# A change to a kernel

A Trainium2 kernel in raw Bass. Each change is traced through the code before it is run; then its result is given, and at the end why.

## The inputs

From the reference program:

~~~python
kernel_name = 'mk_seq_preln_d1_jaxref_r8_f879c2'
~~~

The reference program's inputs, by name, type and shape:

~~~text
L0_attn_x: float32 [8, 512, 128]
L0_attn_w_qkv: float32 [384, 128]
L0_attn_w_proj: float32 [128, 128]
L0_attn_q_norm_w: float32 [8]
L0_attn_k_norm_w: float32 [8]
L0_ffn_signatures_raw: float32 [64, 128]
L0_ffn_knot_values: float32 [8]
L0_ffn_temperature: float32 [1]
L0_ffn_compress_w1: float32 [128, 32]
L0_ffn_compress_b1: float32 [32]
L0_ffn_compress_w2: float32 [32, 2]
L0_ffn_compress_b2: float32 [2]
L0_ffn_spline_w1: float32 [64, 2, 16]
L0_ffn_spline_b1: float32 [64, 16]
L0_ffn_spline_w2: float32 [64, 16, 1]
L0_ffn_spline_b2: float32 [64, 1]
L0_ffn_directions: float32 [64, 128]
L0_ffn_norm_gamma: float32 [128]
L0_ffn_norm_beta: float32 [128]
L0_ffn_output_scale: float32 [1]
~~~

## The kernel

This version passes the check below. Parts that the changes do not touch are left out, as marked.

~~~python
from contextlib import ExitStack
import numpy as np
import concourse.bass as bass
from concourse import mybir
F32 = mybir.dt.float32
BF16 = mybir.dt.bfloat16
ALU = mybir.AluOpType
ACT = mybir.ActivationFunctionType
AX = mybir.AxisListType
P = 128
B, T, D = 8, 512, 128
H, HD = 16, 8
TT = T // P
NT = B * TT
NQ = H // 4
NP = 3
ROWS = 6 * HD
SROWS = ROWS + NP
Q_PARTS = (0, 0, 0, 1, 1, 2)
K_PARTS = (0, 1, 2, 0, 1, 0)
SLOTS = 5
SW = 1024
VW = 32
NTILE, TPC, NCL = 64, 8, 8
GRID, COMP, KNOTS = 16, 32, 8
NSC = NCL + NTILE + COMP
NG = TT * NCL
LINKS = 23
TABW = 4 * GRID + 1 + D
EPS_LN, EPS_RMS = 1e-5, 1e-6
SCALE = HD ** -0.5
THETA = 32.0
BIG = 3.0e38
MASKED = -1.0e30
SAFE = 70.0
GROUPS = ((0, 4), (4, 7), (7, 8))
SPLINED = ((0, 4), (4, 6), (6, 8))
CHUNKS = ((0, 2), (2, 4), (4, 6), (6, 8))
C_ID = 0
C_MASK = C_ID + P
C_COS = C_MASK + P
C_SIN = C_COS + TT * HD
C_STEP = C_SIN + TT * HD
C_J = C_STEP + KNOTS
C_PREF = C_J + KNOTS
C_EPS = C_PREF + 8
NCONST = C_EPS + 2
V_QW = 0
V_KW = V_QW + HD
V_KNOT = V_KW + HD
V_TEMP = V_KNOT + KNOTS
# ... lines 52 to 54 left out
V_GAM = V_B2 + 2
V_BET = V_GAM + D
V_OS = V_BET + D
NVEC = V_OS + 1
def unit_of(kb, c):
    hh, gg = c // 2, c % 2
    if kb == 0:
        return 3 * gg, 512 * hh
    if kb == 2:
        return 2, 512 * hh + 256 * gg
    return 3 * gg + 1, 512 * hh + (384 if kb == 3 else 0)
def build(nc, x_d, wqkv_d, wproj_d, sig_d, cw1_d, tab_d, vec_d, const_d, out_d):
    with ExitStack() as ctx:
        def sb(name, shape, dt=F32):
            return ctx.enter_context(nc.sbuf_tensor(name, shape, dt))
        def psum(name, shape):
            return ctx.enter_context(nc.psum_tensor(name, shape, F32))
        def sem(name):
            return ctx.enter_context(nc.semaphore(name))
# ... lines 74 to 143 left out
        scratch = nc.dram_tensor("stacks", [B, 2, H, HD, 6, T], BF16, kind="Internal").ap()
# ... lines 145 to 185 left out
        def over_batches(eng, body):
            for b in range(2):
                body(b)
            with eng.Fori(2, B - 3) as b:
                body(b)
            for b in range(B - 3, B):
                body(b)
        def either(eng, main):
            eng.wait_ge(beyond_ready, 1)
            far = eng.value_load(beyond[0:1, 0:1], min_val=0, max_val=1)
            with eng.If(far > 0):
                main(True)
            with eng.Else():
                main(False)
        def tiles_of(batches):
            return slice(batches[0] * TT, batches[1] * TT)
        def place(b):
            return b if isinstance(b, int) else 2
        def later(i, n):
            return i >= n if isinstance(i, int) else True
        def norm_bank(i):
            return psS[:, 0, 512 * i:512 * i + 512] if isinstance(i, int) and i < 2 else psA[:, :]
        def projection_bank(i, t):
            return (psA[:, :], psC[:, :], psO[:, 0], psO[:, 1])[t] if isinstance(i, int) and i < 2 else psA[:, :]
        def heads_bank(i, qk):
            if isinstance(i, int) and i == 0:
                return psS[:, 1, 512 * qk:512 * qk + 512]
            return psC[:, :] if isinstance(i, int) and i == 1 and qk == 1 else psA[:, :]
# ... lines 214 to 227 left out
            def store_parts(i):
                for qk in range(2):
                    sp.wait_ge(parts_done, i * 2 + (qk + 1))
                    rows = scratch[i, qk].rearrange("h d r t -> (h d) r t")
                    for first, n in ((0, 3), (3, 2), (5, 1)):
                        if qk == 0:
                            src = parts[:, 0, Q_PARTS[first]].unsqueeze(1).broadcast_to([P, n, T])
                        else:
                            src = parts[:, 1, K_PARTS[first]:K_PARTS[first] + n, :]
                        sp.dma_start(rows[:, first:first + n, :], src).then_inc(scr_done, 16)
            def load_stack(i, j):
                if later(i, 1):
                    sp.wait_ge(s_ready, (i - 1) * (NQ * SLOTS) + (j + 1) * SLOTS)
                for qk, st in ((0, stq), (1, stk)):
                    for hh in range(2):
                        h = 4 * j + 2 * hh
                        sp.dma_start(st[64 * hh:64 * hh + ROWS, j],
                                     scratch[i, qk, h:h + 2].rearrange("g d r t -> (d r) g t"))\
                          .then_inc(stack_in[j], 16)
            def load_stacks(i):
                sp.wait_ge(scr_done, (i + 1) * (6 * 16))
                for j in range(NQ):
                    load_stack(i, j)
# ... lines 251 to 254 left out
            def body(b):
                k = place(b)
                if k < B - 1:
                    load_stacks(b + 1)
                if k < B - 2:
                    store_parts(b + 2)
# ... lines 261 to 271 left out
            def transposes(dst, srcs):
                for t, s in enumerate(srcs):
                    ins = nc.tensor.transpose(dst[:, t * P:(t + 1) * P], s, ident)
                return ins
            def norm_transposed(i):
                pe.wait_ge(xn_ready, i + 1)
                if later(i, 2):
                    pe.wait_ge(rest_done, 2 * i)
                transposes(norm_bank(i), [xn[:, t, :] for t in range(TT)]).then_inc(t1_done, 1)
            def project(i, t):
                if t == 0:
                    pe.wait_ge(xnT_done, i + 1)
                if isinstance(i, int) and i < 2:
                    if i == 1:
                        pe.wait_ge(z_copied, t + 1)
                elif t > 0:
                    pe.wait_ge(z_copied, i * TT + t)
                nc.tensor.matmul(projection_bank(i, t)[:, 0:3 * D], xnT[:, t * P:(t + 1) * P], wqkv[:, :],
                                 start=True, stop=True).then_inc(z_done, 1)
            def qk_transposed(i, qk):
                if qk == 0:
                    pe.wait_ge(qkr_done, i + 1)
                    if later(i, 1):
                        pe.wait_ge(z_copied, (i + 1) * TT)
                    if later(i, 4):
                        pe.wait_ge(got_copied, 2 * i - 6)
                elif later(i, 2):
                    pe.wait_ge(rest_done, 2 * i + 1)
                transposes(heads_bank(i, qk), [qkr[:, t, qk, :] for t in range(TT)]).then_inc(kt_done, 1)
# ... lines 301 to 358 left out
            def quad_transposed(b, j, free, value):
                n = b * NQ + j
                pe.wait_ge(o_copied, n + 1)
                pe.wait_ge(free, value)
                transposes(psC, [oT[:, j % 2, t * P:(t + 1) * P] for t in range(TT)]).then_inc(ot_done, 1)
            def heads_transposed(i):
                pe.wait_ge(on_done, (i + 1) * NQ)
                transposes(psC, [on[:, t, :] for t in range(TT)]).then_inc(op_done, 1)
            def output_projection(i):
                pe.wait_ge(onT_done, i + 1)
                for t in range(TT):
                    ins = nc.tensor.matmul(psC[:, t * D:(t + 1) * D], turned[:, t * P:(t + 1) * P], wproj[:, :],
                                           start=True, stop=True)
                ins.then_inc(pr_done, 1)
            def router_transposed(i, free, value):
                pe.wait_ge(xf1_ready, i + 1)
                pe.wait_ge(free, value)
                transposes(psC, [xf1[:, t, :] for t in range(TT)]).then_inc(xt_done, 1)
            def router_scores(i):
                if isinstance(i, int) and i == 0:
                    pe.wait_ge(wsc_ready, 1)
                pe.wait_ge(xfT_done, i + 1)
                for t in range(TT):
                    ins = nc.tensor.matmul(psC[:, t * NSC:(t + 1) * NSC], turned[:, t * P:(t + 1) * P], wsc[:, :],
                                           start=True, stop=True)
                ins.then_inc(sc_done, 1)
            def hot_transposed(i):
                pe.wait_ge(hot_ready, i + 1)
                if isinstance(i, int) and i >= B - 4:
                    pe.wait_ge(rest_done, 2 * B)
                else:
                    pe.wait_ge(z_copied, (i + 5) * TT)
                if later(i, 1):
                    pe.wait_ge(got_copied, 2 * i)
                transposes(psA, [hot[:, 2 * u:2 * u + 2, :].rearrange("p t n -> p (t n)") for u in range(2)])\
                    .then_inc(hot_done, 1)
            def gather(i, a, bank=psA):
                if a == 0:
                    pe.wait_ge(hotT_ready, i + 1)
                elif bank is psA:
                    pe.wait_ge(got_copied, 2 * i + 1)
                else:
                    pe.wait_ge(sc_copied, B)
                half = slice(NTILE * a, NTILE * (a + 1))
                for u in range(2):
                    ins = nc.tensor.matmul(bank[:, u * 256:u * 256 + TABW], hotT[half, u * P:(u + 1) * P], tab[half, :],
                                           start=True, stop=True)
                ins.then_inc(got_done, 1)
# ... lines 407 to 451 left out
            def last_ones():
                i = B - 1
                quad_transposed(i, 3, on_done, B * NQ - 1)
                heads_transposed(i)
                output_projection(i)
                router_transposed(i, x1_done, B)
                router_scores(i)
                hot_transposed(i - 1)
                gather(i - 1, 0)
                gather(i - 1, 1)
                hot_transposed(i)
                gather(i, 0)
                gather(i, 1, psC)
            pe.wait_ge(const_in, 16)
            pe.wait_ge(w_in, 7 * 16)
            norm_transposed(0)
            for t in range(TT):
                project(0, t)
            norm_transposed(1)
            qk_transposed(0, 0)
            qk_transposed(0, 1)
            for t in range(TT):
                project(1, t)
            qk_transposed(1, 0)
            qk_transposed(1, 1)
            pe.wait_ge(masks_ready, 1)
            pe.wait_ge(rest_done, 2)
            pe.wait_ge(zeros_ready, 2)
            def main(exact):
                if exact:
                    maxima(0, 0)
                for s in range(SLOTS):
                    scores(0, 0, s)
                over_batches(pe, lambda b: body(b, exact))
            either(pe, main)
            last_ones()
        @block.scalar
        def _(act):
            def exp_tables():
                nc.scalar.preload_act_table_set("natural_log_exp_and_others")
            def tanh_tables():
                nc.scalar.preload_act_table_set("exp_and_others")
            exp_tables()
            def rsqrt_start(out, tmp, in_, scale, eps, log_sem, done_sem, i):
                nc.scalar.activation(tmp, in_, ACT.Ln, bias=eps, scale=scale).then_inc(log_sem, 1)
                act.wait_ge(log_sem, i + 1)
                nc.scalar.activation(out, tmp, ACT.Exp, scale=-0.5).then_inc(done_sem, 1)
            def norm1(i):
                act.wait_ge(mv1, i + 1)
                rsqrt_start(lnr[:, 1, :], lnr[:, 0, :], mv[:, :, 1], 1.0, eps_ln, ln1, r01, i)
            def norm2(i):
                act.wait_ge(mv2, i + 1)
                rsqrt_start(lnrb[:, 1, :], lnrb[:, 0, :], mvb[:, :, 1], 1.0, eps_ln, ln2, r02, i)
            def norm_heads(i):
                act.wait_ge(ss_done, 2 * i + 2)
                rsqrt_start(rr[:, 1, :], rr[:, 5, :], rr[:, 0, :], 1.0 / HD, eps_rms, lnq, rq0, i)
            def copy_projected(i, t):
                act.wait_ge(z_done, i * TT + (t + 1))
                if t == 0 and later(i, 1):
                    act.wait_ge(zn_done, i)
                    act.wait_ge(v_moved, i)
                bank = projection_bank(i, t)
                nc.scalar.activation(zqk[:, t, :], bank[:, 0:2 * D], ACT.Copy)
                nc.scalar.activation(vtok[:, 0, t, :], bank[:, 2 * D:3 * D], ACT.Copy).then_inc(z_copied, 1)
            def exponentials(b, j, s):
                g = b * (NQ * SLOTS) + (j * SLOTS + s)
                act.wait_ge(s_ready, g + 1)
                if s == 0 and later(b * NQ + j, 2):
                    act.wait_ge(pv_done, b * NQ + (j - 1))
                nc.scalar.activation(pt[:, j % 2, s * SW:(s + 1) * SW], psS[:, (j * SLOTS + s) % 2, :],
                                     ACT.Exp).then_inc(exp_done, 1)
            def copy_heads(i):
                act.wait_ge(op_done, i + 1)
                nc.scalar.activation(turned[:, :], psC[:, :], ACT.Copy).then_inc(onT_done, 1)
            def copy_router(i):
                act.wait_ge(xt_done, i + 1)
                nc.scalar.activation(turned[:, :], psC[:, :], ACT.Copy).then_inc(xfT_done, 1)
            def gate_exp(i, r):
                if r == 0:
                    act.wait_ge(sc_copied, i + 1)
                    if later(i, 1):
                        act.wait_ge(u7_ready, 2 * i)
                    nc.scalar.activation(ex[:, :].rearrange("p (t c) -> p t c", c=NCL), sc[:, :, 0:NCL], ACT.Exp,
                                         scale=nrt[:, 0:1]).then_inc(ex_done, 1)
                else:
                    act.wait_ge(sel_ready, i + 1)
                    nc.scalar.activation(ex[:, :], sel[:, :], ACT.Exp, scale=nrt[:, 0:1]).then_inc(ex_done, 1)
            def copy_hot(i):
                act.wait_ge(hot_done, i + 1)
                nc.scalar.activation(hotT[:, :], psA[:, 0:2 * P], ACT.Copy).then_inc(hotT_ready, 1)
            def copy_got(i, a, bank=psA):
                act.wait_ge(got_done, 2 * i + (a + 1))
                src = bank[:, :].rearrange("p (t n) -> p t n", t=2)
                nc.scalar.activation(got[:, i, a:TT:2, :], src[:, :, 0:TABW], ACT.Copy).then_inc(got_copied, 1)
            def gelu(g):
                c = tiles_of(GROUPS[g])
                act.wait_ge(hid_ready, GROUPS[g][1])
                nc.scalar.activation(hidf[:, c, :], hidf[:, c, :], ACT.Gelu).then_inc(gelu_done, 1)
            def tanh(g):
                c = tiles_of(GROUPS[g])
                act.wait_ge(comp_ready, g + 1)
                nc.scalar.activation(comp[:, :, c], comp[:, :, c], ACT.Tanh).then_inc(tanh_done, 1)
            def last_norm(k):
                c = tiles_of(CHUNKS[k])
                act.wait_ge(mv3, k + 1)
                rsqrt_start(lnrc[:, 1, c], lnrc[:, 0, c], mvc[:, c, 1], 1.0, eps_ln, ln3, r03, k)
            def load_shift(b, j):
                n = b * NQ + j
                act.wait_ge(shift_ready, n + 1)
                for c in range(4):
                    hh, gg = c // 2, c % 2
                    act.dma_start(stq[64 * hh + ROWS:64 * hh + SROWS, j, gg, :], shift[c * NP:(c + 1) * NP, :])\
                       .then_inc(shift_in, 16)
            def body(b, exact):
                k = place(b)
                for s in range(NQ * SLOTS):
                    j = s // SLOTS
                    bb, jj = (b, j + 1) if j < NQ - 1 else (b + 1, 0)
                    if j < NQ - 1 or k < B - 1:
                        if exact and s % SLOTS == 0:
                            load_shift(bb, jj)
                        exponentials(bb, jj, s % SLOTS)
                    if k < B - 2:
                        if s in (3, 5, 7, 9):
                            copy_projected(b + 2, (s - 3) // 2)
                        if s == 11:
                            norm_heads(b + 2)
                    if k < B - 3 and s == 8:
                        norm1(b + 3)
                    if k >= 2:
                        if s == 12:
                            copy_hot(b - 2)
                        if s in (13, 15):
                            copy_got(b - 2, (s - 13) // 2)
                    if k >= 1:
                        if s == 4:
                            copy_heads(b - 1)
                        if s == 7:
                            norm2(b - 1)
                        if s == 11:
                            copy_router(b - 1)
                        if s == 14:
                            gate_exp(b - 1, 0)
                        if s == 19 and k < B - 1:
                            gate_exp(b - 1, 1)
                    if (k, s) == (B - 2, 0):
                        gelu(0)
                        exp_tables()
                    if (k, s) == (B - 2, 18):
                        tanh(0)
                        exp_tables()
                    if (k, s) == (B - 1, 9):
                        last_norm(0)
                    if (k, s) == (B - 1, 14):
                        gelu(1)
                        tanh_tables()
            def last_ones():
                i = B - 1
                tanh(1)
                copy_heads(i)
                gate_exp(i - 1, 1)
                exp_tables()
                norm2(i)
                copy_router(i)
                copy_hot(i - 1)
                gate_exp(i, 0)
                copy_got(i - 1, 0)
                copy_got(i - 1, 1)
                gelu(2)
                tanh_tables()
                gate_exp(i, 1)
                tanh(2)
                exp_tables()
                last_norm(1)
                last_norm(2)
                copy_hot(i)
                copy_got(i, 0)
                copy_got(i, 1, psC)
                last_norm(3)
            act.wait_ge(const_in, 16)
            norm1(0)
            norm1(1)
            for t in range(TT):
                copy_projected(0, t)
            norm_heads(0)
            for t in range(TT):
                copy_projected(1, t)
            norm_heads(1)
            norm1(2)
            def main(exact):
                if exact:
                    load_shift(0, 0)
                for s in range(SLOTS):
                    exponentials(0, 0, s)
                over_batches(act, lambda b: body(b, exact))
            either(act, main)
            last_ones()
        @block.vector
        def _(dve):
            ncv = nc.vector
            prepared = [0]
            def prep(ins):
                prepared[0] += 1
                ins.then_inc(prep_step, 1)
                dve.wait_ge(prep_step, prepared[0])
            def prepare_signatures():
                ncv.tensor_scalar(sg[:, 0], sig[:, :], 0.3, None, ALU.is_gt)
                prep(ncv.tensor_scalar(sg[:, 1], sig[:, :], -0.3, None, ALU.is_lt))
                prep(ncv.tensor_tensor(sg[:, 2], sg[:, 0], sg[:, 1], ALU.subtract))
                prep(ncv.tensor_tensor(sg[:, 0], sg[:, 2], sig[:, :], ALU.subtract))
                prep(ncv.tensor_tensor(wsc[:, NCL:NCL + NTILE], sig[:, :], sg[:, 0], ALU.add))
                tiles = wsc[:, NCL:NCL + NTILE].rearrange("p (c t) -> p t c", t=TPC)
                prep(ncv.tensor_tensor(csum[:, 0], tiles[:, 0], tiles[:, 1], ALU.add))
                for t in range(2, TPC):
                    prep(ncv.tensor_tensor(csum[:, 0], csum[:, 0], tiles[:, t], ALU.add))
                ncv.tensor_scalar(csum[:, 1], csum[:, 0], 0.0, None, ALU.is_gt)
                prep(ncv.tensor_scalar(sg[:, 0, 0:NCL], csum[:, 0], 0.0, None, ALU.is_lt))
                ncv.tensor_tensor(wsc[:, 0:NCL], csum[:, 1], sg[:, 0, 0:NCL], ALU.subtract).then_inc(wsc_ready, 1)
            def prepare_gates():
                prep(ncv.tensor_scalar(nrt[:, 0:1], vec[:, V_TEMP:V_TEMP + 1], 1e-6, None, ALU.add))
                prep(ncv.reciprocal(nrt[:, 1:2], nrt[:, 0:1]))
                ncv.tensor_scalar(nrt[:, 0:1], nrt[:, 1:2], -1.0, None, ALU.mult)
                ncv.tensor_tensor(dk[:, :], vec[:, V_KNOT + 1:V_KNOT + KNOTS], vec[:, V_KNOT:V_KNOT + KNOTS - 1],
                                  ALU.subtract)
                ncv.tensor_reduce(wabs[:, 0:1], vec[:, V_QW:V_QW + HD], axis=AX.X, op=ALU.max,
                                  apply_absolute_value=True)
                prep(ncv.tensor_reduce(wabs[:, 1:2], vec[:, V_KW:V_KW + HD], axis=AX.X, op=ALU.max,
                                       apply_absolute_value=True))
                prep(ncv.tensor_tensor(wabs[:, 2:3], wabs[:, 0:1], wabs[:, 1:2], ALU.mult))
                ncv.tensor_scalar(beyond[:, :], wabs[:, 2:3], SAFE / (HD * SCALE), None, ALU.is_gt)\
                   .then_inc(beyond_ready, 1)
                ncv.tensor_copy(ident_b[:, :], ident)
                ncv.tensor_copy(mask_b[:, :], const[:, C_MASK:C_MASK + P]).then_inc(masks_ready, 1)
            def prepare_rotation():
                dve.wait_ge(const_in, 16)
                dve.wait_ge(w_in, 7 * 16)
                ncv.tensor_scalar(wsq[:, 0], vec[:, V_QW:V_QW + HD], SCALE, None, ALU.mult)
                prep(ncv.tensor_copy(wsq[:, 1], vec[:, V_KW:V_KW + HD]))
                cos = const[:, C_COS:C_COS + TT * HD].rearrange("p (t d) -> p t d", t=TT)
                sin = const[:, C_SIN:C_SIN + TT * HD].rearrange("p (t d) -> p t d", t=TT)
                half = HD // 2
                for qk in range(2):
                    w = wsq[:, qk, :].unsqueeze(1)
                    ncv.tensor_tensor(cwt[:, :, qk, :], cos, w.broadcast_to([P, TT, HD]), ALU.mult)
                    ncv.tensor_tensor(swt[:, :, qk, 0:half], sin[:, :, 0:half],
                                      w[:, :, half:HD].broadcast_to([P, TT, half]), ALU.mult)
                    ins = ncv.tensor_tensor(swt[:, :, qk, half:HD], sin[:, :, half:HD],
                                            w[:, :, 0:half].broadcast_to([P, TT, half]), ALU.mult)
                ins.then_inc(rope_ready, 1)
            def carry():
                ncv.memset(gap[:, :], 0.0)
            def stats(src, st, m, stat_sem, mv_sem, i):
                for t in range(TT):
                    ins = ncv.bn_stats(st[:, t, :], src[:, t, :])
                ins.then_inc(stat_sem, 1)
                dve.wait_ge(stat_sem, i + 1)
                carry()
                for t in range(TT):
                    ins = ncv.bn_aggr(m[:, t, :], st[:, t, :])
                ins.then_inc(mv_sem, 1)
            def refine(v_in, scale, eps, r, buf, nw, i):
                ncv.tensor_scalar(buf[:, 2, :], v_in, scale, eps, ALU.mult, ALU.add)
                ncv.tensor_tensor(buf[:, 3, :], r, r, ALU.mult).then_inc(nw, 1)
                dve.wait_ge(nw, 3 * i + 1)
                ncv.scalar_tensor_tensor(buf[:, 2, :], buf[:, 2, :], -0.5, buf[:, 3, :], ALU.mult, ALU.mult)\
                   .then_inc(nw, 1)
                dve.wait_ge(nw, 3 * i + 2)
                return ncv.scalar_tensor_tensor(buf[:, 4, :], buf[:, 2, :], 1.5, r, ALU.add, ALU.mult)\
                    .then_inc(nw, 1)
            def norm1_stats(i):
                if isinstance(i, int) and i < 2:
                    dve.wait_ge((x0_in, x1_in)[i], 16)
                else:
                    dve.wait_ge(xr_in, 16 * (B - 2))
                stats(xs[:, i], st6, mv, stat1, mv1, i)
            def norm1(i):
                dve.wait_ge(r01, i + 1)
                refine(mv[:, :, 1], 1.0, EPS_LN, lnr[:, 1, :], lnr, nw1, i)
                dve.wait_ge(nw1, 3 * i + 3)
                if later(i, 1):
                    dve.wait_ge(t1_done, i)
                for t in range(TT):
                    ins = ncv.tensor_scalar(xn[:, t, :], xs[:, i, t, :], mv[:, t, 0:1], lnr[:, 4, t:t + 1],
                                            ALU.subtract, ALU.mult)
                ins.then_inc(xn_ready, 1)
            def copy_norm(i):
                dve.wait_ge(t1_done, i + 1)
                if later(i, 1):
                    dve.wait_ge(z_done, i * TT)
                ncv.tensor_copy(xnT[:, :], norm_bank(i)).then_inc(xnT_done, 1)
            def head_sums(i, a):
                ts = slice(2 * a, 2 * a + 2)
                dve.wait_ge(z_copied, i * TT + (2 * a + 2))
                if later(i, 1):
                    dve.wait_ge(ss_done, 2 * i + (a - 1))
                ncv.tensor_tensor(sq[:, ts, :], zqk[:, ts, :], zqk[:, ts, :], ALU.mult).then_inc(sq_done, 1)
                dve.wait_ge(sq_done, 2 * i + (a + 1))
                if later(i, 1):
                    dve.wait_ge(nwq, 3 * i)
                n = 2 * 2 * H
                ncv.tensor_reduce(rr[:, 0, a * n:(a + 1) * n], sq[:, ts, :].rearrange("p t (g d) -> p (t g) d", d=HD),
                                  axis=AX.X, op=ALU.add).then_inc(ss_done, 1)
            def head_norm(i):
                dve.wait_ge(rq0, i + 1)
                if later(i, 1):
# ... lines 757 to 766 left out
            def rotate_cos(i):
                dve.wait_ge(zn_done, i + 1)
                if later(i, 1):
                    dve.wait_ge(kt_done, 2 * i)
                ncv.tensor_tensor(q4, z4, cw.broadcast_to([P, 2 * TT, H, HD]), ALU.mult).then_inc(rope_a, 1)
            def rotate_sum(i):
                dve.wait_ge(rope_a, i + 1)
                dve.wait_ge(rope_b, i + 1)
                ncv.tensor_tensor(q4, q4, b4, ALU.add).then_inc(qkr_done, 1)
            def split(i, qk):
                dve.wait_ge(kt_done, 2 * i + (qk + 1))
                if qk == 0 and later(i, 1):
                    dve.wait_ge(scr_done, 6 * 16 * i)
                    dve.wait_ge(parts_done, 2 * i)
                bank = heads_bank(i, qk)
                ncv.tensor_copy(parts[:, qk, 0, :], bank).then_inc(p1_done, 1)
                dve.wait_ge(p1_done, 2 * i + (qk + 1))
                ncv.tensor_tensor(rest[:, qk, :], bank, parts[:, qk, 0, :], ALU.subtract).then_inc(rest_done, 1)
                dve.wait_ge(rest_done, 2 * i + (qk + 1))
                ncv.tensor_copy(parts[:, qk, 1, :], rest[:, qk, :]).then_inc(p2_done, 1)
# ... lines 787 to 813 left out
            def copy_quad(b, j):
                n = b * NQ + j
                dve.wait_ge(pv_done, n + 1)
                if later(n, 2):
                    dve.wait_ge(ot_done, n - 1)
                ncv.tensor_copy(oT[:, j % 2, :], psO[:, j % 2, :]).then_inc(o_copied, 1)
            def normalise(b, j):
                n = b * NQ + j
                dve.wait_ge(ot_done, n + 1)
                o = psC[:, :].rearrange("p (t c w) -> p t c w", t=TT, w=VW)
                ncv.reciprocal(rec[:, :, :], o[:, :, :, HD]).then_inc(rec_done, 1)
                dve.wait_ge(rec_done, n + 1)
                if j == 0 and later(b, 1):
                    dve.wait_ge(op_done, b)
                ncv.tensor_tensor(on[:, :, 32 * j:32 * j + 32].rearrange("p t (c d) -> p t c d", d=HD),
                                  o[:, :, :, 0:HD], rec[:, :, :].unsqueeze(3).broadcast_to([P, TT, 4, HD]),
                                  ALU.mult).then_inc(on_done, 1)
            def residual(i):
                dve.wait_ge(pr_done, i + 1)
                ncv.tensor_tensor(xs[:, i], psC[:, :].rearrange("p (t d) -> p t d", t=TT), xs[:, i], ALU.add)\
                   .then_inc(x1_done, 1)
            def norm2_stats(i):
                dve.wait_ge(x1_done, i + 1)
                carry()
                stats(xs[:, i], st6b, mvb, stat2, mv2, i)
            def norm2(i):
                dve.wait_ge(r02, i + 1)
                refine(mvb[:, :, 1], 1.0, EPS_LN, lnrb[:, 1, :], lnrb, nw2, i)
                dve.wait_ge(nw2, 3 * i + 3)
                if later(i, 1):
                    dve.wait_ge(xt_done, i)
                    dve.wait_ge(xf_stored, i)
                for t in range(TT):
                    ins = ncv.tensor_scalar(xf1[:, t, :], xs[:, i, t, :], mvb[:, t, 0:1], lnrb[:, 4, t:t + 1],
                                            ALU.subtract, ALU.mult)
                ins.then_inc(xf1_ready, 1)
            def copy_scores(i):
                dve.wait_ge(sc_done, i + 1)
                if later(i, 1):
                    dve.wait_ge(hid_ready, i)
                    dve.wait_ge(ex_done, 2 * i)
                ncv.tensor_copy(sc[:, :, :].rearrange("p t n -> p (t n)"), psC[:, 0:TT * NSC]).then_inc(sc_copied, 1)
            def link(ins, i, n):
                ins.then_inc(gate_step, 1)
                dve.wait_ge(gate_step, i * LINKS + n)
            def gates_start(i, r):
                n = r * 12
                dve.wait_ge(ex_done, 2 * i + (r + 1))
                link(ncv.tensor_scalar(ex[:, :], ex[:, :], 1.0, None, ALU.add), i, n + 1)
                link(ncv.reciprocal(gate[:, :], ex[:, :]), i, n + 2)
                ncv.tensor_scalar(u7[:, :], gate[:, :], float(KNOTS - 1), None, ALU.mult).then_inc(u7_ready, 1)
# ... lines 865 to 884 left out
            def choose_cluster(i):
                gates_finish(i, 0, hot_c)
                c3 = hot_c[:, :].rearrange("p (t c) -> p t c", c=NCL)
                s4 = step[:, :, :].rearrange("p (t a) c -> p t a c", t=TT)
                link(ncv.tensor_tensor(s4, sc[:, :, NCL:NCL + NTILE].rearrange("p t (c a) -> p t a c", c=NCL),
                                       c3.unsqueeze(2).broadcast_to([P, TT, TPC, NCL]), ALU.mult), i, 12)
                ncv.tensor_reduce(sel[:, :].rearrange("p (t a) -> p t a", a=TPC), s4, axis=AX.X, op=ALU.add)\
                   .then_inc(sel_ready, 1)
            def choose_tile(i):
                gates_finish(i, 1, hot_t)
                c3 = hot_c[:, :].rearrange("p (t c) -> p t c", c=NCL)
                t3 = hot_t[:, :].rearrange("p (t c) -> p t c", c=NCL)
                if later(i, 1):
                    dve.wait_ge(hot_done, i)
                ncv.tensor_tensor(hot[:, :, :].rearrange("p t (c a) -> p t c a", c=NCL),
                                  c3.unsqueeze(3).broadcast_to([P, TT, NCL, TPC]),
                                  t3.unsqueeze(2).broadcast_to([P, TT, NCL, TPC]), ALU.mult).then_inc(hot_ready, 1)
            n = [0]
            def chain(ins):
                n[0] += 1
                ins.then_inc(end_step, 1)
                dve.wait_ge(end_step, n[0])
            def compress(g):
                c = tiles_of(GROUPS[g])
                dve.wait_ge(prod_ready, 2 * g + 2)
                ncv.tensor_reduce(comp[:, 0, c], prod0[:, c, :], axis=AX.X, op=ALU.add)
                chain(ncv.tensor_reduce(comp[:, 1, c], prod1[:, c, :], axis=AX.X, op=ALU.add))
                shape = [P, 2, c.stop - c.start]
                ncv.tensor_tensor(comp[:, :, c], comp[:, :, c],
                                  vec[:, V_B2:V_B2 + 2].unsqueeze(2).broadcast_to(shape), ALU.add)\
                   .then_inc(comp_ready, 1)
            def splines(g):
                c = tiles_of(SPLINED[g])
                m0, m1, m = m01[:, 0, c], m01[:, 1, c], mag[:, c]
                dve.wait_ge(tanh_done, g + 1)
                dve.wait_ge(got_copied, 2 * SPLINED[g][1])
                if g == 0:
                    dve.wait_ge(parts_done, 2 * B)
                w1 = gotf[:, c, 0:2 * GRID].rearrange("p t (a n) -> p a t n", a=2)
                for a in range(2):
                    ins = ncv.tensor_tensor(m01[:, a, c], w1[:, a],
                                            comp[:, a, c].unsqueeze(2).broadcast_to([P, c.stop - c.start, GRID]),
                                            ALU.mult)
                chain(ins)
                chain(ncv.tensor_tensor(m0, m0, m1, ALU.add))
                chain(ncv.tensor_tensor(m0, m0, gotf[:, c, 2 * GRID:3 * GRID], ALU.add))
                chain(ncv.tensor_scalar(m0, m0, 0.0, None, ALU.max))
                chain(ncv.tensor_tensor(m1, m0, gotf[:, c, 3 * GRID:4 * GRID], ALU.mult))
                chain(ncv.tensor_reduce(m, m1, axis=AX.X, op=ALU.add))
                chain(ncv.tensor_tensor(m, m, gotf[:, c, 4 * GRID], ALU.add))
                ncv.tensor_scalar(m, m, vec[:, V_OS:V_OS + 1], None, ALU.mult).then_inc(mag_ready, 1)
            def spline_out(k):
                c = tiles_of(CHUNKS[k])
                dve.wait_ge(mag_ready, k)
                for t in range(c.start, c.stop):
                    ins = ncv.scalar_tensor_tensor(xff[:, t, :], gotf[:, t, 4 * GRID + 1:TABW], mag[:, t:t + 1],
                                                   xff[:, t, :], ALU.mult, ALU.add)
                ins.then_inc(y_ready, 1)
            def end_stats(k):
                c = tiles_of(CHUNKS[k])
                dve.wait_ge(y_ready, k + 1)
                for t in range(c.start, c.stop):
                    ins = ncv.bn_stats(st6c[:, t, :], xff[:, t, :])
                ins.then_inc(stat3, 1)
                dve.wait_ge(stat3, k + 1)
                for t in range(c.start, c.stop):
                    ins = ncv.bn_aggr(mvc[:, t, :], st6c[:, t, :])
                ins.then_inc(mv3, 1)
            def norm3(k):
                c = tiles_of(CHUNKS[k])
                dve.wait_ge(r03, k + 1)
                refine(mvc[:, c, 1], 1.0, EPS_LN, lnrc[:, 1, c], lnrc[:, :, c], nw3, k)
                dve.wait_ge(nw3, 3 * k + 3)
                for t in range(c.start, c.stop):
                    ins = ncv.tensor_scalar(xff[:, t, :], xff[:, t, :], mvc[:, t, 0:1], lnrc[:, 4, t:t + 1],
                                            ALU.subtract, ALU.mult)
                ins.then_inc(yn_ready, 1)
            def centre(k):
                c = tiles_of(CHUNKS[k])
                dve.wait_ge(mv3, k + 1)
                for t in range(c.start, c.stop):
                    ins = ncv.scalar_tensor_tensor(xff[:, t, :], xff[:, t, :], mvc[:, t, 0:1],
                                                   vec[:, V_GAM:V_GAM + D], ALU.subtract, ALU.mult)
                ins.then_inc(centred, 1)
            def finish(k):
                c = tiles_of(CHUNKS[k])
                dve.wait_ge(r03, k + 1)
                refine(mvc[:, c, 1], 1.0, EPS_LN, lnrc[:, 1, c], lnrc[:, :, c], nw3, k)
                dve.wait_ge(nw3, 3 * k + 3)
                dve.wait_ge(centred, 1)
                dve.wait_ge(beta_in, k + 1)
                for t in range(c.start, c.stop):
                    ins = ncv.scalar_tensor_tensor(xsf[:, t, :], xff[:, t, :], lnrc[:, 4, t:t + 1], xsf[:, t, :],
                                                   ALU.mult, ALU.add)
                    if t % TT == TT - 1:
                        ins.then_inc(last_ready, 1)
            def body(b, exact):
                k = place(b)
                for s in range(NQ * SLOTS):
                    j = s // SLOTS
                    bb, jj = (b, j + 1) if j < NQ - 1 else (b + 1, 0)
                    if exact and s % SLOTS == 0 and (j < NQ - 1 or k < B - 1):
                        maxima(bb, jj)
                    if s == 0:
                        if k >= 1:
                            copy_quad(b - 1, 3)
                        if k >= 2:
                            gates_start(b - 2, 1)
                    if s == 1:
                        if k < B - 2:
                            copy_norm(b + 2)
                        if k >= 1:
                            normalise(b - 1, 3)
                    if s == 3 and k >= 2:
                        choose_tile(b - 2)
                    if s == 5:
                        copy_quad(b, 0)
                        if k >= 1:
                            residual(b - 1)
                            norm2_stats(b - 1)
                        if k < B - 2:
                            head_sums(b + 2, 0)
                    if s == 7:
                        if k < B - 3:
                            norm1_stats(b + 3)
                        normalise(b, 0)
                    if s == 8 and k >= 1:
                        norm2(b - 1)
                    if s == 9:
                        if k < B - 2:
                            head_sums(b + 2, 1)
                        if k < B - 3:
                            norm1(b + 3)
                    if s == 10:
                        copy_quad(b, 1)
                    if s == 11 and k < B - 2:
                        head_norm(b + 2)
                        rotate_cos(b + 2)
                    if s == 13 and k >= 1:
                        copy_scores(b - 1)
                    if s == 15:
                        normalise(b, 1)
                        if k >= 1:
                            gates_start(b - 1, 0)
                        copy_quad(b, 2)
                        if k < B - 2:
                            rotate_sum(b + 2)
                    if s == 16 and 1 <= k < B - 1:
                        choose_cluster(b - 1)
                    if s == 18:
                        if k < B - 2:
                            split(b + 2, 0)
                        normalise(b, 2)
                    if s == 19 and k < B - 2:
                        split(b + 2, 1)
                    if (k, s) == (B - 2, 8):
                        compress(0)
                    if (k, s) == (B - 1, 0):
                        splines(0)
                    if (k, s) == (B - 1, 8):
                        end_stats(0)
                    if (k, s) == (B - 1, 19):
                        compress(1)
                    if (k, s) == (B - 1, 13):
                        norm3(0)
            def last_ones():
                i = B - 1
                copy_quad(i, 3)
                choose_cluster(i - 1)
                normalise(i, 3)
                gates_start(i - 1, 1)
                splines(1)
                residual(i)
                norm2_stats(i)
                norm2(i)
                choose_tile(i - 1)
                copy_scores(i)
                gates_start(i, 0)
                end_stats(1)
                choose_cluster(i)
                gates_start(i, 1)
                compress(2)
                end_stats(2)
                choose_tile(i)
                norm3(1)
                norm3(2)
                splines(2)
                spline_out(3)
                end_stats(3)
                centre(3)
                finish(3)
            norm1_stats(0)
            norm1(0)
            copy_norm(0)
            norm1_stats(1)
            prepare_rotation()
            prepare_gates()
            head_sums(0, 0)
            head_sums(0, 1)
            norm1(1)
            head_norm(0)
            rotate_cos(0)
            copy_norm(1)
            rotate_sum(0)
            split(0, 0)
            split(0, 1)
            head_sums(1, 0)
            head_sums(1, 1)
            head_norm(1)
            rotate_cos(1)
            norm1_stats(2)
            rotate_sum(1)
            split(1, 0)
            split(1, 1)
            norm1(2)
            prepare_signatures()
            def main(exact):
                n[0] = 0
                if exact:
                    maxima(0, 0)
                over_batches(dve, lambda b: body(b, exact))
            either(dve, main)
            last_ones()
        @block.gpsimd
        def _(pool):
            ncg = nc.gpsimd
            one = const[:, C_J + 1:C_J + 2].unsqueeze(1)
            ncg.memset(stk[:, :, :, :], 1.0)
            ncg.memset(stq[:, :, :, :], 0.0)
            ncg.memset(vaug[:, :, :, :], 0.0).then_inc(zeros_ready, 1)
            pool.wait_ge(const_in, 16)
            pool.wait_ge(zeros_ready, 1)
            ncg.memset(vaug[:, :, :, HD:HD + 1], 1.0).then_inc(zeros_ready, 1)
            pool.wait_ge(zeros_ready, 2)
            def rotate_sin(i):
                pool.wait_ge(zn_done, i + 1)
                if later(i, 1):
                    pool.wait_ge(qkr_done, i)
                half = HD // 2
                for a, c in ((0, half), (half, 0)):
                    ins = ncg.tensor_tensor(b4[:, :, :, a:a + half], z4[:, :, :, c:c + half],
                                            sw[:, :, :, a:a + half].broadcast_to([P, 2 * TT, H, half]), ALU.mult)
                ins.then_inc(rope_b, 1)
            def split(i, qk):
                n = 2 * i + (qk + 1)
                pool.wait_ge(p2_done, n)
                ncg.tensor_tensor(parts[:, qk, 2, :], rest[:, qk, :], parts[:, qk, 1, :], ALU.subtract)\
                   .then_inc(parts_done, 1)
            def values(b, j):
                if later(b, 1):
                    pool.wait_ge(pv_done, b * NQ + (j - (NQ - 1)))
                pool.wait_ge(v_moved, b + 1)
                v = vtok[:, 1, :, 32 * j:32 * j + 32].rearrange("p t (c d) -> p t c d", d=HD)
                ncg.tensor_tensor(vaug[:, :, 4 * j:4 * j + 4, 0:HD], v,
                                  one.unsqueeze(1).broadcast_to([P, TT, 4, HD]), ALU.mult)\
                   .then_inc(v_ready, 1)
            def move_values(i):
                pool.wait_ge(z_copied, (i + 1) * TT)
                if later(i, 1):
                    pool.wait_ge(v_ready, i * NQ)
                ncg.tensor_tensor(vtok[:, 1], vtok[:, 0], one.broadcast_to([P, TT, D]), ALU.mult).then_inc(v_moved, 1)
            def lines(i, r):
                n = 2 * (2 * i + r)
                shape = [P, NG, KNOTS - 1]
                pool.wait_ge(u7_ready, 2 * i + (r + 1))
                ncg.tensor_tensor(line[:, :, :], u7[:, :].unsqueeze(2).broadcast_to(shape),
                                  const[:, C_J:C_J + KNOTS - 1].unsqueeze(1).broadcast_to(shape), ALU.subtract)\
                   .then_inc(line_step, 1)
                pool.wait_ge(line_step, n + 1)
                ncg.tensor_tensor(line[:, :, :], line[:, :, :], dk[:, :].unsqueeze(1).broadcast_to(shape), ALU.mult)\
                   .then_inc(line_step, 1)
                pool.wait_ge(line_step, n + 2)
                ncg.tensor_tensor(line[:, :, :], line[:, :, :],
                                  vec[:, V_KNOT:V_KNOT + KNOTS - 1].unsqueeze(1).broadcast_to(shape), ALU.add)\
                   .then_inc(line_ready, 1)
            def hidden(i):
                pool.wait_ge(sc_copied, i + 1)
                ncg.tensor_tensor(hid[:, i], sc[:, :, NCL + NTILE:NSC],
                                  vec[:, V_B1:V_B1 + COMP].unsqueeze(1).broadcast_to([P, TT, COMP]), ALU.add)\
                   .then_inc(hid_ready, 1)
            def store_xf(i):
                pool.wait_ge(xf1_ready, i + 1)
                ncg.tensor_tensor(xf[:, i], xf1[:, :, :], one.broadcast_to([P, TT, D]), ALU.mult).then_inc(xf_stored, 1)
            def products(g):
                c = tiles_of(GROUPS[g])
                pool.wait_ge(gelu_done, g + 1)
                if g == 0:
                    pool.wait_ge(kt_done, 2 * B)
                for a, prod in enumerate((prod0, prod1)):
                    w2 = vec[:, V_W2 + a * COMP:V_W2 + (a + 1) * COMP]
                    ncg.tensor_tensor(prod[:, c, :], hidf[:, c, :],
                                      w2.unsqueeze(1).broadcast_to([P, c.stop - c.start, COMP]), ALU.mult)\
                       .then_inc(prod_ready, 1)
            def add_beta(k):
                c = tiles_of(CHUNKS[k])
                pool.wait_ge(xf1_ready, CHUNKS[k][1])
                ncg.tensor_tensor(xsf[:, c, :], xsf[:, c, :],
                                  vec[:, V_BET:V_BET + D].unsqueeze(1).broadcast_to([P, c.stop - c.start, D]), ALU.add)\
                   .then_inc(beta_in, 1)
            def scale(k):
                c = tiles_of(CHUNKS[k])
                pool.wait_ge(yn_ready, k + 1)
                ncg.tensor_tensor(xff[:, c, :], xff[:, c, :],
                                  vec[:, V_GAM:V_GAM + D].unsqueeze(1).broadcast_to([P, c.stop - c.start, D]), ALU.mult)\
                   .then_inc(scaled, 1)
            def spline_out(k, group):
                c = tiles_of(CHUNKS[k])
                direction = gotf[:, c, 4 * GRID + 1:TABW]
                pool.wait_ge(mag_ready, group + 1)
                ncg.tensor_tensor(direction, direction,
                                  mag[:, c].unsqueeze(2).broadcast_to([P, c.stop - c.start, D]), ALU.mult)\
                   .then_inc(weighted, 1)
                pool.wait_ge(weighted, k + 1)
                ncg.tensor_tensor(xff[:, c, :], xff[:, c, :], direction, ALU.add).then_inc(y_ready, 1)
            def residual_out(k):
                c = tiles_of(CHUNKS[k])
                pool.wait_ge(scaled, k + 1)
                pool.wait_ge(beta_in, k + 1)
                ncg.tensor_tensor(xsf[:, c, :], xsf[:, c, :], xff[:, c, :], ALU.add).then_inc(out_ready, 1)
            def body(b):
                k = place(b)
                if k >= 1:
                    values(b, 3)
                if k < B - 1:
                    move_values(b + 1)
                if k >= 2:
                    lines(b - 2, 1)
                if k == B - 2:
                    add_beta(0)
                    add_beta(1)
                if k == B - 1:
                    spline_out(0, 0)
                if k < B - 1:
                    values(b + 1, 0)
                if k == B - 2:
                    products(0)
                if k >= 1:
                    store_xf(b - 1)
                if k == B - 1:
                    spline_out(1, 0)
                if k < B - 1:
                    values(b + 1, 1)
                if k < B - 2:
                    rotate_sin(b + 2)
                if k >= 1:
                    hidden(b - 1)
                if k < B - 1:
                    values(b + 1, 2)
                if k >= 1:
                    lines(b - 1, 0)
                if k == B - 1:
                    products(1)
                    scale(0)
                if k < B - 2:
                    split(b + 2, 0)
                    split(b + 2, 1)
            def last_ones():
                i = B - 1
                lines(i - 1, 1)
                add_beta(2)
                spline_out(2, 1)
                store_xf(i)
                hidden(i)
                lines(i, 0)
                products(2)
                add_beta(3)
                lines(i, 1)
                residual_out(0)
                scale(1)
                residual_out(1)
                scale(2)
                residual_out(2)
            pool.wait_ge(rope_ready, 1)
            move_values(0)
            rotate_sin(0)
            split(0, 0)
            split(0, 1)
            for j in range(NQ):
                values(0, j)
            rotate_sin(1)
            split(1, 0)
            split(1, 1)
            over_batches(pool, body)
            last_ones()
def shape_constants():
    c = np.zeros((P, NCONST), np.float32)
    p = np.arange(P)
    c[:, C_ID:C_ID + P] = np.eye(P)
    c[:, C_MASK:C_MASK + P] = np.where(p[None, :] >= p[:, None], 0.0, MASKED)
    freqs = np.float32(THETA) ** (-np.arange(0, HD, 2, dtype=np.float32) / HD)
    ang = np.arange(T, dtype=np.float32)[:, None] * freqs[None, :]
    cos, sin = np.cos(ang).reshape(TT, P, HD // 2), np.sin(ang).reshape(TT, P, HD // 2)
    both = np.concatenate([cos, cos], -1).transpose(1, 0, 2)
    signed = np.concatenate([-sin, sin], -1).transpose(1, 0, 2)
    c[:, C_COS:C_COS + TT * HD] = both.reshape(P, -1)
    c[:, C_SIN:C_SIN + TT * HD] = signed.reshape(P, -1)
    c[:, C_STEP:C_STEP + KNOTS] = [-1, 1, 2, 3, 4, 5, 6, BIG]
    c[:, C_J:C_J + KNOTS] = np.arange(KNOTS)
    c[:, C_PREF:C_PREF + 8] = np.arange(8, 0, -1)
    c[:, C_EPS] = EPS_LN
    c[:, C_EPS + 1] = EPS_RMS
    return c
def kernel(**inputs):
    import concourse.bacc as bacc
    from concourse.bass_utils import run_bass_kernel_spmd
    a = {k: np.asarray(v) for k, v in inputs.items()}
    f = lambda name: a["L0_ffn_" + name]
    table = np.concatenate([f("spline_w1").reshape(NTILE, 2 * GRID), f("spline_b1"),
                            f("spline_w2").reshape(NTILE, GRID), f("spline_b2"), f("directions")], axis=1)
    vector = np.concatenate([a["L0_attn_q_norm_w"], a["L0_attn_k_norm_w"], f("knot_values"), f("temperature"),
                             f("compress_b1"), f("compress_w2").T.reshape(-1), f("compress_b2"),
                             f("norm_gamma"), f("norm_beta"), f("output_scale")])[None]
    arrays = {
        "x": a["L0_attn_x"],
        "w_qkv_t": a["L0_attn_w_qkv"].T,
        "w_proj_t": a["L0_attn_w_proj"].T,
        "signatures_t": f("signatures_raw").T,
        "compress_w1": f("compress_w1"),
        "table": table,
        "vector": vector,
        "shape_constants": shape_constants(),
    }
    arrays = {k: np.ascontiguousarray(v) for k, v in arrays.items()}
    nc = bacc.Bacc("TRN2", target_bir_lowering=False, num_devices=1)
    args = [nc.dram_tensor(k, v.shape, mybir.dt.from_np(v.dtype), kind="ExternalInput").ap()
            for k, v in arrays.items()]
    out = nc.dram_tensor("out", (B, T, D), F32, kind="ExternalOutput").ap()
    build(nc, *args, out)
    r = run_bass_kernel_spmd(nc, [arrays], core_ids=[0])
    return r.results[0]["out"]
~~~

## The check

Each version is built for the chip and then run in the instruction-level simulator with its race detector on. The run must end, and the outputs must be finite and agree with the reference within bounds. A version can fail by a data race, a semaphore race, a deadlock, NaN or inf, wrong values, a read of memory that it has not written, or a refusal by the build. The simulator fills memory that was never written with NaN and refuses most reads of bytes that still belong to an earlier tile.

## Change 1, to the kernel above

~~~diff
--- before.py
+++ after.py
@@ -1043,34 +1043,31 @@
                         splines(0)
                     if (k, s) == (B - 1, 8):
                         end_stats(0)
-                    if (k, s) == (B - 1, 19):
-                        compress(1)
-                    if (k, s) == (B - 1, 13):
-                        norm3(0)
             def last_ones():
                 i = B - 1
                 copy_quad(i, 3)
+                normalise(i, 3)
+                compress(1)
                 choose_cluster(i - 1)
-                normalise(i, 3)
-                gates_start(i - 1, 1)
-                splines(1)
                 residual(i)
                 norm2_stats(i)
+                gates_start(i - 1, 1)
                 norm2(i)
                 choose_tile(i - 1)
                 copy_scores(i)
                 gates_start(i, 0)
-                end_stats(1)
+                splines(1)
                 choose_cluster(i)
                 gates_start(i, 1)
+                end_stats(1)
                 compress(2)
+                choose_tile(i)
                 end_stats(2)
-                choose_tile(i)
                 norm3(1)
-                norm3(2)
                 splines(2)
                 spline_out(3)
                 end_stats(3)
+                norm3(2)
                 centre(3)
                 finish(3)
             norm1_stats(0)
~~~

### Trace

1. Hunk contents, in order.
   - `body`: `compress(1)` at (B-1, 19) is removed (comp tiles 4 to 6, `prod_ready`, `comp_ready`, `end_step`).
   - `body`: `norm3(0)` at (B-1, 13) is removed (`xff` tiles 0 and 1, `lnrc`, `r03`, `nw3`, `yn_ready`).
   - `last_ones`: `normalise(i, 3)` moves ahead of `choose_cluster(i - 1)`, and `compress(1)` is inserted between them.
   - `gates_start(i - 1, 1)` moves behind `norm2_stats(i)`.
   - `splines(1)` moves behind `gates_start(i, 0)`.
   - `end_stats(1)` moves behind `gates_start(i, 1)`.
   - `choose_tile(i)` goes ahead of `end_stats(2)`.
   - `norm3(2)` goes behind `end_stats(3)`.

2. `compress(1)`: does its new place starve anything? It waits `prod_ready >= 2 * g + 2` = 4. On Pool `products(1)` stands in `body` for k = 7, ahead of `scale(0)`, and needs `gelu_done >= 2`, which `gelu(1)` gives at (7, 14) on ScalarE. Then `comp_ready` reaches 2 and `tanh(1)`, first in ScalarE's `last_ones`, can run. The `chain` counter follows DVE program order: `n[0]` restarts in each `main`, and both branches end on the same number, so the waits on `end_step` stay consistent. This placement closes.

3. `normalise(7, 3)` before `choose_cluster(6)`: it waits `ot_done >= 32`, which `quad_transposed(i, 3, on_done, B * NQ - 1)` gives after `on_done >= 31` and `o_copied >= 32`. `copy_quad(7, 3)` is still ahead and `normalise(7, 2)` ran at s = 18. PE does not need `choose_cluster` for it, so it closes.

4. `gates_start(6, 1)` waits `ex_done >= 14`. `choose_cluster(6)` gives `sel_ready` 7, and `gate_exp(6, 1)` follows `tanh(1)` and `copy_heads(7)`; the latter needs `op_done >= 8`, given after `on_done >= 32` of step 3. `residual(7)` needs `pr_done >= 8`, which comes from PE after `onT_done`. No cycle appears here. `gates_finish` is left out, so its waits on Pool's lines are not judged.

5. Removal of `norm3(0)`: is it called anywhere else? The new `last_ones` calls `norm3(1)` and `norm3(2)`, and `finish(3)` handles chunk 3. No call with k = 0 remains in DVE's `body` or `last_ones`. The diff drops it without a counterpart, unlike `compress(1)`.

6. What waited on it? `norm3` is the only printed source of `yn_ready`: `ins.then_inc(yn_ready, 1)`. Pool's `scale(0)` in `body` at k = 7 waits `yn_ready >= 1`; `scale(1)` and `scale(2)` wait 2 and 3. Only two calls remain, so the value can reach at most 2, and `scale(2)` would never pass its 3.

7. Could `norm3(1)` give the first increment in time to free `scale(0)`? Its `refine` gets i = 1 and the `nw3` semaphore. The instruction `ncv.tensor_tensor(buf[:, 3, :], r, r, ALU.mult).then_inc(nw, 1)` would be the first increment ever, taking `nw3` from 0 to 1. The next line is `dve.wait_ge(nw, 3 * i + 1)`, which needs 4. The missing three increments belonged to `refine` for k = 0. No other printed engine increments `nw3`, so DVE stops here for ever and `yn_ready` stays 0.

8. Pool meets the block earlier in its own queue. After `products(1)` it reaches `scale(0)` and stands at `yn_ready >= 1`. Behind it on Pool are `lines(6, 1)`, `spline_out(2, 1)`, `store_xf(7)`, `hidden(7)` and `residual_out`. `lines(6, 1)` is thus never issued; `choose_tile(6)` on DVE calls `gates_finish(i, 1, hot_t)`, whose wait is left out, but it may already stop DVE there. In either case DVE cannot get past `norm3(1)`, so Pool is never released.

9. The remaining moves: `splines(1)` waits `tanh_done >= 2` and `got_copied >= 12`; the latter covers batches up to 5, whose tiles 4 and 5 it reads. `end_stats(1)` waits `y_ready >= 2`, given by Pool's `spline_out(1, 0)`, which precedes `scale(0)`. `norm3(2)` after `end_stats(3)` would wait `r03 >= 3`, from `last_norm(2)`, which does not depend on chunk 3. `choose_tile(i)` before `end_stats(2)` lengthens no printed cycle. None of these shows a race before the stop.

10. Weighing: the lost `norm3(0)` is certain on every schedule, since counts on `yn_ready` and `nw3` fall short whatever the timing. Pool should hang at `scale(0)` in the last batch, with DVE stopping at `choose_tile(6)` or at latest in `norm3(1)`. No data race or wrong value is shown ahead of that, and tile 0 and 1 output is never reached. The forecast is a deadlock.

Verdict before the run: it deadlocks (chance of passing: 2 in 100).

### Result

The version deadlocked.

~~~text
DeadlockException: Deadlock detected!
simulate(): machine quiescent with 25 timeline(s) still parked — deadlock:
  core 0 I-10854: parked on SemWait { wait: SyncWait { sync_type: semaphore, id: 178, ant_name: Some("line_ready"), wait_mode: sem_ge_imm, wait_value: Some(14), wait_reg: None }, receive_overhead_ns: 7 }
  core 0 I-11399: parked on SemWait { wait: SyncWait { sync_type: semaphore, id: 195, ant_name: Some("yn_ready"), wait_mode: sem_ge_imm, wait_value: Some(1), wait_reg: None }, receive_overhead_ns: 35 }
[cut]
~~~

## Trying a fix

Steps 5, 6 and 8 found it: `yn_ready` 1 is Pool's `scale(0)`; `line_ready` 14 is likely `choose_tile(6)` in left-out `gates_finish`. The message is cut. Repair must supply `norm3(0)` before both `choose_tile(i - 1)` and `norm3(1)`; its former slot does, behind `end_stats(0)`.

~~~diff
--- before.py
+++ after.py
@@ -1044,4 +1044,6 @@
                     if (k, s) == (B - 1, 8):
                         end_stats(0)
+                    if (k, s) == (B - 1, 13):
+                        norm3(0)
             def last_ones():
                 i = B - 1
~~~

`last_norm(0)` feeds `norm3(0)`, which takes `nw3` to 3 and `yn_ready` to 1, so `scale(0)` lets Pool reach `lines(6, 1)`. The later counts then fit: `splines(1)` gives `mag_ready` 2 before `choose_cluster(7)` needs `lines(7, 0)`, and `end_stats(2)` precedes both `norm3(1)` and `splines(2)`. The new risk is a race in the moved calls, through buffers whose allocations are left out; it looks small beside the closed counts. Chance of passing: 90 in 100.

The patched version passed the check.

The run confirms that the restored call removes the deadlock and that the other moves pass with it; the patched version was not run on a chip. The patch cures the fault and gives up only the removal of `norm3(0)` from `body`. By the printed counts, a place in `last_ones` ahead of `choose_tile(i - 1)` would also serve; no run tested it. The cause's reading through `gates_finish` rests on left-out lines and is rightly marked likely.

## Why change 1 failed

The rule comes from the code's counts: every waited count needs an increment that the waiting queues do not themselves hold back. Before the change, `norm3(0)` stood at `(B - 1, 13)`, behind `end_stats(0)` and ahead of all of `last_ones`, and so kept it. A chip would hang too: the Trainium skill's hang page names an unsatisfiable set of semaphore waits as a cause of hangs. Not run there.

The trace in hindsight. The forecast of a deadlock was right. Steps 5 and 6 decided it. Step 8 left open, because `gates_finish` is left out, whether the DVE "may already stop" at `choose_tile(6)`. The message makes that likely, so the `nw3` stop of step 7 was sound arithmetic but was likely not reached. The patched version bears out step 9 in that the remaining moves passed.

Small false counts, none of them deciding: step 1's "comp tiles 4 to 6" are tiles 16 to 27, since `tiles_of` multiplies by `TT` = 4, and its "`xff` tiles 0 and 1" are tiles 0 to 7. Step 9's "tiles 4 and 5" are 16 to 23. Step 10's "tile 0 and 1 output" is tiles 0 to 7.

To carry over. When a change moves calls from a loop body to a tail, match every removed call to its new place. For one that vanished, look for waits on its semaphores on the other engines, and for later calls whose wait values count its increments.
